# A change to a kernel

A Trainium2 kernel in Tile for eight cores. Each change is traced through the code before it is run; then its result is given, and at the end why.

## The inputs

From the reference program:

~~~python
kernel_name = 'mk_adj_ffn_d1_adj_r2_23b90b'
~~~

The reference program's inputs, by name, type and shape, before any split over the cores:

~~~text
x: bfloat16 [3327, 128]
adj: bfloat16 [3327, 3327]
L0_gnn_gat_W: bfloat16 [3, 128, 128]
L0_gnn_gat_a: bfloat16 [3, 256, 1]
L0_gnn_edge_Wih: bfloat16 [384, 128]
L0_gnn_edge_Whh: bfloat16 [384, 128]
L0_gnn_edge_bih: bfloat16 [384]
L0_gnn_edge_bhh: bfloat16 [384]
L0_gnn_node_Wih: bfloat16 [384, 128]
L0_gnn_node_Whh: bfloat16 [384, 128]
L0_gnn_node_bih: bfloat16 [384]
L0_gnn_node_bhh: bfloat16 [384]
L0_ffn_Wr: bfloat16 [128, 8]
L0_ffn_br: bfloat16 [8]
L0_ffn_ln_g: bfloat16 [8, 128]
L0_ffn_ln_b: bfloat16 [8, 128]
L0_ffn_W1: bfloat16 [8, 128, 512]
L0_ffn_b1: bfloat16 [8, 512]
L0_ffn_W2: bfloat16 [8, 512, 128]
L0_ffn_b2: bfloat16 [8, 128]
~~~

## The kernel

This version passes the check below. Parts that the changes do not touch are left out, as marked.

~~~python
import ml_dtypes
import numpy as np
import concourse.bass as bass
from concourse import mybir
N = 3327
D = 128
NC = 8
L = 416
Q = 104
KT = 26
NE = 8
H = 512
NH = 3
EPS = 1e-5
LO = 71.0
TOP = 70.0
RNG = LO + TOP
HB = 70.0
CUT = RNG - 16.0
HTOP = 80.0
F32 = mybir.dt.float32
BF = mybir.dt.bfloat16
U32 = mybir.dt.uint32
I32 = mybir.dt.int32
AF = mybir.ActivationFunctionType
OP = mybir.AluOpType
AX = mybir.AxisListType
PARTS = ((0, 2), (2, 4))
def input_shard_spec():
    return {}
# ... lines 31 to 54 left out
def _general(tc, ins, out, cdram):
    nc = tc.nc
    x, adj = ins["x"], ins["adj"]
    V, S, T_ = nc.vector, nc.scalar, nc.tensor
    B, W, LT = Q, N + 1, N - 128 * (KT - 1)
    table = nc.dram_tensor("scores_tab", [6, W], F32)
    with tc.sbuf_pool(name="g_sb", bufs=1) as gp, tc.psum_pool(name="g_ps", bufs=1) as pp:
        def ft(shape, name, dt=F32):
            return gp.tile(shape, dt, name="g_" + name)
        def pt():
            return pp.tile([128, 512], F32, name="g_pt", tag="pt", bufs=2)
        def ptb():
            return pp.tile([128, 1024], BF, name="g_ptb", tag="ptb", bufs=1)
        def pa(i):
            return pp.tile([128, 512], F32, name="g_pa%d" % i, tag="pa%d" % i, bufs=1)
# ... lines 70 to 78 left out
        def turn(dst, src, np_, nf):
            p = pt()
            T_.transpose(p[0:nf, 0:np_], src, idf[0:np_, 0:np_])
            V.tensor_copy(dst, p[0:nf, 0:np_])
        def norm(dst, src, np_, nm):
            st = ft([np_, 6], "st" + nm)
            m = ft([np_, 2], "m" + nm)
            V.bn_stats(st[:], src)
            V.bn_aggr(m[:], st[:])
            S.activation(m[:, 1:2], m[:, 1:2], AF.Sqrt, bias=epsc[0:np_, :])
            V.reciprocal(m[:, 1:2], m[:, 1:2])
            V.tensor_scalar(dst, src, m[:, 0:1], m[:, 1:2], OP.subtract, OP.mult)
# ... lines 91 to 118 left out
        G = ft([128, KT, 12], "G")
# ... lines 120 to 139 left out
        at, c = {}, 0
        for k, n in vecs:
            src = ins[k][:].rearrange("(g d) -> g d", d=D) if n == 3 else ins[k][:, :].rearrange("e (c d) -> (e c) d", d=D)
            nc.sync.dma_start(out=rowb[0:n, :], in_=src)
            V.tensor_copy(rowf[0:n, :], rowb[0:n, :])
# ... lines 145 to 168 left out
        A = ft([B, W], "A", BF)
# ... lines 170 to 172 left out
        def load(r0):
            nc.sync.dma_start(out=A[:, 0:N], in_=adj[bass.ds(r0, B), :])
            V.tensor_tensor(dt_[:], A[:, bass.ds(r0, B)], eye, OP.mult)
            V.tensor_reduce(de[:], dt_[:], AX.X, OP.add)
            V.tensor_tensor(A[:, bass.ds(r0, B)], A[:, bass.ds(r0, B)], off, OP.mult)
        def tile_T(t):
            p = ptb()
            T_.transpose(p[:, 0:B], A[:, t * 128:(t + 1) * 128], idb[0:B, 0:B])
            return p
# ... lines 182 to 302 left out
def kernel(tc, ins, outs):
# ... lines 304 to 306 left out
    V, S, G, T_ = nc.vector, nc.scalar, nc.gpsimd, nc.tensor
# ... lines 308 to 310 left out
    with tc.sbuf_pool(name="const", bufs=1) as cp, \
         tc.sbuf_pool(name="big", bufs=1) as bp, \
         tc.sbuf_pool(name="work", bufs=2) as wp, \
         tc.psum_pool(name="ps", bufs=1) as pp:
        tp_tags, tp_n = ['tp', 'py'], [0]
        def tpt():
            tp_n[0] += 1
            return pp.tile([128, 1024], BF, tag=tp_tags[tp_n[0] % len(tp_tags)], bufs=1, name="tp")
        def mm():
            return pp.tile([128, 512], F32, tag="mm", bufs=2, name="mm")
        def bigt():
            return pp.tile([128, 2048], BF, tag="big", bufs=2, name="bigt")
        def big():
            return pp.tile([128, 2, 512], F32, tag="big", bufs=2, name="big")
        NM = max(T1 - T0 for T0, T1 in PARTS) * Q
        ct = cp.tile([128, 628], BF, name="ct")
        epsc = cp.tile([128, 3], F32, name="epsc")
        scr = cp.tile([128, 1], F32, name="scr")
        iof = cp.tile([128, 128], BF, name="iof")
        ist = bp.tile([128, 128, KT], BF, name="ist", tag="W2")
        G.iota(iof[:], pattern=[[1, 128]], base=1, channel_multiplier=0, allow_small_or_imprecise_dtypes=True)
        xs = bp.tile([128, KT, D], BF, name="xs", tag="xs")
        A = bp.tile([Q, 4, N + 1], BF, name="A", tag="A")
# ... lines 334 to 339 left out
        sa = cp.tile([6, D], BF, name="sa")
        gw = cp.tile([D, NH, D], BF, name="gw")
# ... lines 342 to 349 left out
        sm = cp.tile([28, D], BF, name="sm")
        xl = cp.tile([Q, 4, D], BF, name="xl")
# ... lines 352 to 357 left out
        for T in range(4):
            n = Q if T < 3 else Q - 8
            nc.sync.dma_start(out=A[0:n, T, 0:N], in_=adj[bass.ds(r0 + T, n, 4), :])
        nc.sync.dma_start(out=xl[0:96].rearrange("q t d -> q (t d)"),
# ... lines 362 to 367 left out
        for k in ("edge_Wih", "edge_Whh", "node_Wih", "node_Whh"):
            gru_n[k] = cp.tile([D, 3, D], BF, name="n_" + k)
# ... lines 370 to 375 left out
        dg = cp.tile([1, Q, 4], BF, name="dg")
# ... lines 377 to 382 left out
        W1 = bp.tile([D, NE, H], BF, name="W1")
        nc.sync.dma_start(out=W1[:], in_=ins["L0_ffn_W1"][:, :, :].rearrange("e d h -> d e h"))
        b2 = cp.tile([NE, D], BF, name="b2")
        nc.sync.dma_start(out=b2[:], in_=ins["L0_ffn_b2"][:, :])
        wr = cp.tile([D, NE], BF, name="wr")
        nc.sync.dma_start(out=wr[:], in_=ins["L0_ffn_Wr"][:, :])
        br = cp.tile([Q, NE], BF, name="br")
        nc.sync.dma_start(out=br[:], in_=ins["L0_ffn_br"][:].partition_broadcast(Q))
        idb = ct[:, 0:128]
        idf = cp.tile([128, 128], F32, name="idf")
        selu = cp.tile([128, NH], F32, name="selu")
        iot = cp.tile([Q, NE], F32, name="iot")
        onesb = cp.tile([128, 128], BF, name="onesb")
        G.memset(onesb[:], 1.0)
        Gs = cp.tile([128, KT, 32], BF, name="Gs")
        G.memset(Gs[:], 0.0)
        wS = cp.tile([128, KT, 32], BF, name="wS")
        G.memset(wS[:], 0.0)
        onr = cp.tile([1, 128], BF, name="onr")
        G.memset(onr[:], 1.0)
        def stats(src, st, ts):
            for t in ts:
                V.bn_stats(st[:, t, :], src(t))
        def mean_var(st, parts, n, mu, vv, nm):
            dm = cp.tile([parts, n], F32, name=nm + "dm")
            V.tensor_tensor(mu, st[:, :, 1], st[:, :, 4], OP.add)
            V.tensor_tensor(dm[:], st[:, :, 1], st[:, :, 4], OP.subtract)
            V.tensor_tensor(vv, st[:, :, 2], st[:, :, 5], OP.add)
            V.tensor_scalar(mu, mu, 0.5, None, OP.mult)
            V.scalar_tensor_tensor(dm[:], dm[:], 0.25, dm[:], OP.mult, OP.mult)
            V.scalar_tensor_tensor(vv, vv, 1.0 / D, dm[:], OP.mult, OP.add)
        def rsqrt(y, v, shape, nm):
            t = cp.tile(shape, F32, name=nm + "nt")
            V.tensor_scalar(y.bitcast(I32), v.bitcast(I32), -0.5, float(0x5F1FFFF9), OP.mult, OP.add)
            for a, b in ((-0.703952253, 0.703952253 * 2.38924456), (-0.5, 1.5)):
                V.tensor_tensor(t[:], y, y, OP.mult)
                V.scalar_tensor_tensor(t[:], t[:], a, v, OP.mult, OP.mult)
                V.scalar_tensor_tensor(y, t[:], b, y, OP.add, OP.mult)
        def split3(dst, src, shape, nm):
            r1 = cp.tile(shape, F32, name=nm + "r1")
            V.tensor_copy(dst(0), src)
            V.tensor_tensor(r1[:], src, dst(0), OP.subtract)
            V.tensor_copy(dst(1), r1[:])
            V.tensor_tensor(dst(2), r1[:], dst(1), OP.subtract)
        AT = bp.tile([128, KT, L], BF, name="AT")
        P = bp.tile([128, KT, L], BF, name="P", tag="P")
        xT = bp.tile([D, KT, 128], BF, name="xT", tag="xT")
        mu = cp.tile([128, KT], F32, name="mu")
        rs = cp.tile([128, KT], F32, name="rs")
        ast = cp.tile([128, KT, 6], F32, name="ast")
        def undiag(T):
            dsl = A[:, T, bass.ds(pid_v * L + T, Q, 4)]
            V.tensor_tensor(dsl, dsl, ct[0:Q, 369:473], OP.mult)
        def transA(T, copy8):
            Ar = A[:, T, :].rearrange("q (p t) -> q t p", t=KT)
            p = bigt()
            for i in range(18):
                o = (i // 9) * 1024 + (i % 9) * Q
                T_.transpose(p[:, o:o + Q], Ar[:, i, :], idb[0:Q, 0:Q])
            S.copy(AT[:, 0:18, T * Q:(T + 1) * Q].rearrange("p (b t) q -> p b t q", b=2),
                   p[:].rearrange("p (b n) -> p b n", b=2)[:, :, 0:9 * Q].rearrange("p b (t q) -> p b t q", q=Q))
            p = tpt()
            for i in range(8):
                T_.transpose(p[:, i * Q:(i + 1) * Q], Ar[:, 18 + i, :], idb[0:Q, 0:Q])
            copy8(AT[:, 18:26, T * Q:(T + 1) * Q], p[:, 0:8 * Q].rearrange("p (t q) -> p t q", q=Q))
        def mask(T):
            c = slice(T * Q, (T + 1) * Q)
            V.tensor_scalar(P[:, 18:26, c], AT[:, 18:26, c], 0.0, None, OP.is_gt)
            V.tensor_scalar(P[:, 0:18, c], AT[:, 0:18, c], 0.0, None, OP.is_gt)
        E_ = mybir.EngineType
        mr = tc.manual_schedule(engines={E_.PE, E_.DVE, E_.Activation})
        mr.__enter__()
        hs = bp.tile([128, D + 5, KT], BF, name="hs", tag="hs")
# ... lines 456 to 470 left out
        saT = cp.tile([128, 6], BF, name="saT")
        gwT = cp.tile([D, NH, D], BF, name="gwT")
        S.copy(saT[:], p[:, 0:6])
        S.copy(gwT[:].rearrange("p a b -> p (a b)"), p[:, 128:128 + NH * D])
        transA(0, S.copy)
        p = mm()
        for h in range(NH):
            T_.matmul(p[:, h:h + 1], gwT[:, h, :], saT[:, 2 * h:2 * h + 1], start=True, stop=True)
        wa = cp.tile([D, NH], F32, name="wa")
        wr1 = cp.tile([D, NH], F32, name="wr1")
        waS = cp.tile([D, 9], BF, name="waS")
        cs = cp.tile([128, NH], F32, name="cs")
# ... lines 483 to 496 left out
        transA(1, S.copy)
        p9 = mm()
        T_.matmul(p9[:, 0:9], onesb[:, :], waS[:], start=True, stop=True)
        pg = mm()
        for t in range(KT):
            T_.matmul(pg[:, 9 * t:9 * t + 9], xT[:, t, :], waS[:], start=True, stop=True)
        S.activation(rs[:], rs[:], AF.Sqrt, bias=epsc[:, 0:1])
        mask(0)
        gt = cp.tile([128, KT, NH], F32, name="gt")
        gm = cp.tile([128, KT, NH], F32, name="gm")
        gr1 = cp.tile([128, KT, NH], F32, name="gr1")
# ... lines 508 to 524 left out
        mask(3)
        ps = mm()
        pu = mm()
        us = wp.tile([128, L], F32, name="us", bufs=1)
        el = cp.tile([NH, Q, 4], F32, name="el")
        def score(T0, T1):
            for t in range(KT):
                g = t % 4
                T_.matmul(ps[32 * g:32 * g + 32, T0 * Q:T1 * Q], Gs[:, t, :], P[:, t, T0 * Q:T1 * Q],
                          start=(t < 4), stop=(t >= KT - 4), tile_position=(0, 32 * g), skip_group_check=True)
        def gather(T0, T1):
            c0, c1 = T0 * Q, T1 * Q
            S.copy(us[:, c0:c1], ps[:, c0:c1])
            T_.matmul(pu[0:NH, c0:c1], selu[:], us[:, c0:c1], start=True, stop=True)
            S.copy(el[:, :, T0:T1].rearrange("h q t -> h t q"), pu[0:NH, c0:c1].rearrange("h (t q) -> h t q", q=Q))
        sp = tpt()
        T_.transpose(sp[:, 0:28], sm[:, :], idb[0:28, 0:28])
        smT = cp.tile([128, 28], F32, name="smT")
        Ce = cp.tile([D, NE, D], BF, name="Ce")
        def make_Ce(e):
            S.activation(Ce[:, e, 0:D - 1], ct[:, 137:264], AF.Copy, scale=smT[:, e:e + 1])
            S.copy(Ce[:, e, D - 1:D], smT[:, 8 + e:9 + e])
# ... lines 547 to 555 left out
        atd = nc.dram_tensor("adj_cols", [128 * KT, L], BF)
# ... lines 557 to 559 left out
        bias = cp.tile([D, 8], F32, name="bias")
# ... lines 561 to 565 left out
        whA = bp.tile([128, 4, D, KT], BF, name="whA", tag="A")
        ngs = cp.tile([128, 9], F32, name="ngs")
# ... lines 568 to 570 left out
        def negatives_s(i0, i1):
            for i in range(i0, i1):
                S.activation(junk_s, AT[:, 2 * i:2 * i + 2, :], AF.Relu, scale=-1.0, accum_out=ngs[:, i:i + 1])
        def negatives_v(i):
            V.tensor_scalar(junk_v, AT[:, 10 + 4 * i:14 + 4 * i, :], 0.0, 0.0, OP.min, OP.add,
                            accum_out=ngs[:, 5 + i:6 + i])
        negatives_s(0, 2)
        ev = cp.tile([128, NH, KT], F32, name="ev")
# ... lines 579 to 583 left out
        xc = bp.tile([128, D, KT], BF, name="xc", tag="xc")
        rsb = cp.tile([128, KT], BF, name="rsb")
        def centre(d0, d1):
            G.tensor_tensor(xc[:, d0:d1, :], xs[:, :, d0:d1].rearrange("p t d -> p d t"),
                            mu[:].unsqueeze(1).broadcast_to([128, d1 - d0, KT]), OP.subtract)
            V.tensor_tensor(hs[:, d0:d1, :], xc[:, d0:d1, :], rsb[:].unsqueeze(1).broadcast_to([128, d1 - d0, KT]), OP.mult)
# ... lines 590 to 593 left out
        def gru_w(k):
            p = tpt()
            for g in range(3):
                T_.transpose(p[:, g * D:(g + 1) * D], gru_n[k][:, g, :], idb)
            gruT[k] = cp.tile([D, 3, D], BF, name="t_" + k)
            S.copy(gruT[k][:].rearrange("p a b -> p (a b)"), p[:, 0:3 * D])
        W1p = bp.tile([D, NE, H], BF, name="W1p")
        def w1_mm(e0):
            p = big()
            for i in range(2):
                T_.matmul(p[:, i, :], Ce[:, e0 + i, :], W1[:, e0 + i, :], start=True, stop=True)
            return p
        def w1_cp(e0, p):
            S.copy(W1p[:, e0:e0 + 2, :], p[:])
            add_b1(e0, e0 + 2)
        def add_b1(e0, e1):
            G.dma_start(out=W1p[127:128, e0:e1, :], in_=ins["L0_ffn_b1"][e0:e1, :].unsqueeze(0), accum_op=OP.add)
        wp0 = w1_mm(0)
        ks = ("edge_Wih", "edge_Whh", "node_Wih", "node_Whh")
        nsb = cp.tile([D, L], BF, name="nsb")
        def neighbour_sums(T0, T1, ps, ts):
            c = slice(T0 * Q, T1 * Q)
            n = (T1 - T0) * Q
            for t in ts:
                T_.matmul(ps[:, 0:n], hs[:, 0:D, t], AT[:, t, c], start=(t == 0), stop=(t == KT - 1))
                if t == KT - 1:
                    S.copy(nsb[:, c], ps[:, 0:n])
        pns = pp.tile([128, 512], F32, tag="tp", bufs=1, name="pns")
        neighbour_sums(0, 4, pns, range(0, 6))
        mx = cp.tile([128, NH], F32, name="mx")
        mg = cp.tile([NH, 1], F32, name="mg")
        ex = cp.tile([128, 2, NH, KT], F32, name="ex")
        wE = cp.tile([128, 6, KT], BF, name="wE")
        wR = cp.tile([128, NH, KT], BF, name="wR")
        mk = cp.tile([128, KT], F32, name="mk")
        cu = cp.tile([128, KT], F32, name="cu")
        cb_ = cp.tile([128, 1], BF, name="cb")
        po = cp.tile([128, KT], BF, name="po")
        wh0 = bp.tile([128, D, KT], BF, name="wh0", tag="xT")
# ... lines 633 to 636 left out
        V.tensor_reduce(mx[:], ev[:], AX.X, OP.min)
        p = mm()
        T_.transpose(p[0:NH, 0:128], mx[:], idf[:])
        V.tensor_reduce(mg[:], p[0:NH, 0:128], AX.X, OP.min)
        neighbour_sums(0, 4, pns, range(6, 9))
        p = mm()
        T_.matmul(p[:, 0:NH], mg[:].broadcast_to([NH, 128]), idf[0:NH, 0:NH], start=True, stop=True)
        neighbour_sums(0, 4, pns, range(9, 22))
# ... lines 645 to 651 left out
        def make_wh(h):
            V.tensor_tensor(whs[h], xc[:], wR[:, h:h + 1, :].broadcast_to([128, D, KT]), OP.mult)
# ... lines 654 to 658 left out
        negatives_v(1)
        ps = mm()
        for t in range(KT):
            g = t % 4
            T_.matmul(ps[32 * g:32 * g + 32, 0:L], wS[:, t, :], P[:, t, :],
                      start=(t < 4), stop=(t >= KT - 4), tile_position=(0, 32 * g), skip_group_check=True)
        dsb = cp.tile([128, L], BF, name="dsb")
# ... lines 666 to 671 left out
        poff = pp.tile([128, 512], F32, tag="py", bufs=1, name="poff")
# ... lines 673 to 678 left out
        def dens():
            p = mm()
            for w in range(2):
                for T in range(4):
                    T_.matmul(p[0:12, 128 * w:128 * w + Q], ct[:, 273 + 12 * (4 * w + T):285 + 12 * (4 * w + T)],
                              dsb[:, T * Q:(T + 1) * Q], start=(T == 0), stop=(T == 3))
            return p
        def high(pn, h, c0, n):
            T_.matmul(pn[:, 1, 0:n], whi[:, h, :], ATs[:, c0:c0 + n], start=True, stop=True)
        def numer(h, c0, n, mids={}, hi=True):
            pn = big()
            for t in range(KT):
                for f in mids.get(t, ()):
                    f()
                T_.matmul(pn[:, 0, 0:n], whs[h][:, :, t], AT[:, t, c0:c0 + n], start=(t == 0), stop=(t == KT - 1))
            if hi:
                high(pn, h, c0, n)
            return pn
        rB = cp.tile([D, NH, 2, L], BF, name="rB")
        def spread(h):
            for w in range(2):
                pr = mm()
                for T in range(4):
                    k = 4 * h + T
                    T_.matmul(pr[:, T * Q:(T + 1) * Q], idb[0:12, k:k + 1].broadcast_to([12, 128]), rb[:, w, :],
                              start=True, stop=True)
                S.copy(rB[:, h, w, :], pr[:, 0:L])
        def scaled(h, pn, T0, T1):
            n = (T1 - T0) * Q
            nr = wp.tile([D, 2, n], BF, name="nr%d" % h, tag="nr%d" % h, bufs=1)
            V.tensor_tensor(nr[:], pn[:, :, 0:n], rB[:, h, :, T0 * Q:T1 * Q], OP.mult)
            return nr
        def support(nrs, n, pe):
            for h in range(NH):
                for w in range(2):
                    T_.matmul(pe[:, 0:n], gw[:, h, :], nrs[h][:, w, :],
                              start=(h + w == 0), stop=(h == NH - 1 and w == 1))
            es = wp.tile([D, n], BF, name="es", tag="es")
            V.tensor_copy(es[:], pe[:, 0:n])
            return es
# ... lines 719 to 722 left out
        def mid0():
            box["d"] = dens()
        pn0 = numer(0, T0 * Q, n0, {13: [mid0]}, hi=False)
        p = box["d"]
        dd = cp.tile([12, 2, Q], F32, name="dd")
        sel = cp.tile([12, Q], F32, name="selm")
        ds = cp.tile([12, Q], F32, name="dsel")
        rb = cp.tile([12, 2, Q], BF, name="rb")
# ... lines 731 to 740 left out
        ATs = cp.tile([128, L], BF, name="ATs")
        whi = cp.tile([128, NH, D], BF, name="whi")
        ph_ = pp.tile([128, 512], F32, tag="py", bufs=1, name="ph_")
        for t in range(KT):
            T_.matmul(ph_[:, 0:D + 5], Sel[:, :, t], hs[:, :, t], start=(t == 0), stop=(t == KT - 1))
        hi = cp.tile([128, D + 5], F32, name="hi")
        S.copy(hi[:], ph_[:, 0:D + 5])
        sloti = cp.tile([128, 1], U32, name="sloti")
# ... lines 749 to 759 left out
        mul = cp.tile([Q, 4], F32, name="mul")
        rsl = cp.tile([Q, 4], F32, name="rsl")
        vl = cp.tile([Q, 4], F32, name="vl")
        lst = cp.tile([Q, 4, 6], F32, name="lst")
# ... lines 764 to 767 left out
        hl = cp.tile([Q, 4, D], F32, name="hl")
# ... lines 769 to 773 left out
        W2 = bp.tile([D, NE, 4 * D], BF, name="W2", tag="W2")
        nc.sync.dma_start(out=W2[:], in_=ins["L0_ffn_W2"][:, :, :].rearrange("e (p c) d -> p e (c d)", c=4))
        p = mm()
        T_.matmul(p[:, 0:L], onr[:], dg[:].rearrange("o q t -> o t q"), start=True, stop=True)
        dB = cp.tile([D, L], F32, name="dB")
        S.copy(dB[:], p[:, 0:L])
        p = mm()
        for T in range(4):
            T_.transpose(p[:, T * Q:(T + 1) * Q], hl[:, T, :], idf[0:Q, 0:Q])
        hT = cp.tile([D, L], F32, name="hT")
        hTb = cp.tile([D, L], BF, name="hTb")
        S.copy(hT[:], p[:, 0:L])
        S.copy(hTb[:], p[:, 0:L])
        p = tpt()
        for T in range(4):
            T_.transpose(p[:, T * Q:(T + 1) * Q], xl[:, T, :], idb[0:Q, 0:Q])
        xlT = cp.tile([D, L], BF, name="xlT")
        S.copy(xlT[:], p[:, 0:L])
        def hn_half(kind, b):
            p = mm()
            T_.matmul(p[:, 0:L], gruT[kind + "_Whh"][:, 2, :], hTb[:], start=True, stop=True)
            hn = cp.tile([D, L], F32, name=kind + "hn")
            S.activation(hn[:], p[:, 0:L], AF.Identity, bias=bias[:, b + 3:b + 4], scale=0.5)
            return hn
        def gru(kind, b, hn, src, c0, cn, bank):
            cl = slice(c0, c0 + cn)
            tg = []
            for g in range(2):
                p = bank()
                T_.matmul(p[:, 0:cn], gruT[kind + "_Whh"][:, g, :], hTb[:, cl], start=True, stop=False)
                T_.matmul(p[:, 0:cn], gruT[kind + "_Wih"][:, g, :], src, start=False, stop=True)
                t = wp.tile([D, NM], F32, name="mgate%d" % g, bufs=2)
                S.activation(t[:, 0:cn], p[:, 0:cn], AF.Tanh, bias=bias[:, b + g:b + g + 1], scale=0.5)
                tg.append(t)
            p = bank()
            T_.matmul(p[:, 0:cn], gruT[kind + "_Wih"][:, 2, :], src, start=True, stop=True)
            rn = wp.tile([D, NM], F32, name="mrn", bufs=2)
            V.scalar_tensor_tensor(rn[:, 0:cn], tg[0][:, 0:cn], 1.0, hn[:, cl], OP.add, OP.mult)
            V.tensor_tensor(rn[:, 0:cn], p[:, 0:cn], rn[:, 0:cn], OP.add)
            n = wp.tile([D, NM], F32, name="mnn", bufs=2)
            S.activation(n[:, 0:cn], rn[:, 0:cn], AF.Tanh, bias=bias[:, b + 2:b + 3])
            q = wp.tile([D, NM], F32, name="zd", bufs=2)
            V.tensor_tensor(q[:, 0:cn], hT[:, cl], n[:, 0:cn], OP.subtract)
            V.scalar_tensor_tensor(q[:, 0:cn], tg[1][:, 0:cn], 1.0, q[:, 0:cn], OP.add, OP.mult)
            return n[:, 0:cn], q[:, 0:cn]
        hn_e = hn_half("edge", 0)
        hn_n = hn_half("node", 4)
        X0 = cp.tile([D, L], F32, name="X0")
        def edge(T0, T1, bank):
            cl = slice(T0 * Q, T1 * Q)
            n, q = gru("edge", 0, hn_e, nsb[:, cl], T0 * Q, (T1 - T0) * Q, bank)
            V.scalar_tensor_tensor(X0[:, cl], q, 0.5, n, OP.mult, OP.add)
            V.tensor_tensor(X0[:, cl], X0[:, cl], dB[:, cl], OP.mult)
            V.tensor_tensor(X0[:, cl], X0[:, cl], xlT[:, cl], OP.add)
        ab = [0]
        def bank():
            ab[0] += 1
            return pp.tile([128, 512], F32, tag=("tp", "py")[ab[0] % 2], bufs=1, name="bank")
        pn2 = numer(2, T0 * Q, n0)
        nrs.append(scaled(2, pn2, *PARTS[0]))
        es0 = support(nrs, n0, bank())
        edge(T0, T1, mm)
        dH = cp.tile([D, L], F32, name="dH")
        S.mul(dH[:], dB[:], 0.5)
        wrf = cp.tile([D, NE], F32, name="wrf")
        V.tensor_copy(wrf[:], wr[:])
        p = mm()
        T_.matmul(p[:, 0:NE], onesb[:, :], wr[:], start=True, stop=True)
        csr = cp.tile([128, NE], F32, name="csr")
        V.tensor_copy(csr[:], p[:, 0:NE])
        def middle_a(pt, es, bank):
            T0, T1 = PARTS[pt]
            nT, c0, n_ = T1 - T0, T0 * Q, (T1 - T0) * Q
            cl = slice(c0, c0 + n_)
            tg = []
            for g in (0, 1):
                p = bank()
                T_.matmul(p[:, 0:n_], gruT["node_Whh"][:, g, :], hTb[:, cl], start=True, stop=False)
                T_.matmul(p[:, 0:n_], gruT["node_Wih"][:, g, :], es[:], start=False, stop=True)
                t = wp.tile([D, n_], F32, name="mgate%d" % g, bufs=2)
                S.activation(t, p[:, 0:n_], AF.Tanh, bias=bias[:, 4 + g:5 + g], scale=0.5)
                tg.append(t)
            p = bank()
            T_.matmul(p[:, 0:n_], gruT["node_Wih"][:, 2, :], es[:], start=True, stop=True)
            rn = wp.tile([D, NM], F32, name="mrn", bufs=2)[:, 0:n_]
            V.scalar_tensor_tensor(rn, tg[0], 1.0, hn_n[:, cl], OP.add, OP.mult)
            V.tensor_tensor(rn, p[:, 0:n_], rn, OP.add)
            n = wp.tile([D, NM], F32, name="mnn", bufs=2)[:, 0:n_]
            S.activation(n, rn, AF.Tanh, bias=bias[:, 6:7])
            zd = wp.tile([D, NM], F32, name="zd", bufs=2)[:, 0:n_]
            V.scalar_tensor_tensor(zd, tg[1], 1.0, dH[:, cl], OP.add, OP.mult)
            zc = wp.tile([D, NM], F32, name="zc", bufs=2)[:, 0:n_]
            V.tensor_tensor(zc, zd, hT[:, cl], OP.mult)
            V.tensor_tensor(zd, dB[:, cl], zd, OP.subtract)
            V.tensor_tensor(zc, zc, X0[:, cl], OP.add)
            x1T = wp.tile([D, n_], F32, name="x1T", tag="x1T")
            V.tensor_tensor(x1T[:], zd, n, OP.mult)
            V.tensor_tensor(x1T[:], x1T[:], zc, OP.add)
            return x1T
        mhalf = cp.tile([Q, 4, 2], F32, name="mhalf")
        G.memset(mhalf[:], -0.5)
        def middle_b(pt, x1T):
            T0, T1 = PARTS[pt]
            nT, n_ = T1 - T0, (T1 - T0) * Q
            px = mm()
            for i in range(nT):
                T_.transpose(px[0:Q, i * D:(i + 1) * D], x1T[:, i * Q:(i + 1) * Q], idf[:])
            for i in range(nT):
                T_.matmul(px[0:Q, 400 + i * NE:400 + (i + 1) * NE], x1T[:, i * Q:(i + 1) * Q], wrf[:], start=True, stop=True)
            vv = cp.tile([Q, nT, 2], F32, name="vv_%d" % pt)
            nst = cp.tile([Q, nT, 6], F32, name="nst%d" % pt)
            mva = cp.tile([Q, nT, 2], F32, name="mva%d" % pt)
            for t in range(nT):
                V.bn_stats(nst[:, t, :], px[0:Q, t * D:(t + 1) * D])
            for t in range(nT):
                V.bn_aggr(mva[:, t, :], nst[:, t, :])
            mu2 = mva[:, :, 0]
            V.tensor_scalar(vv[:, :, 1], mva[:, :, 1], 1.0 + EPS, EPS * EPS, OP.mult, OP.add)
            V.tensor_scalar(vv[:, :, 0], mva[:, :, 1], EPS, None, OP.add)
            rr = cp.tile([Q, nT, 2], F32, name="rr_%d" % pt)
            G.tensor_tensor(rr[:], vv[:], mhalf[:, 0:nT, :], OP.pow)
            vv = rr
            xn = wp.tile([Q, nT, D], BF, name="xn", tag="xn")
            G.memset(xn[:, :, D - 1:D], 1.0)
            for i in range(nT):
                V.tensor_scalar(xn[:, i, 0:D - 1], px[0:Q, i * D:(i + 1) * D - 1], mva[:, i, 0:1], vv[:, i, 1:2],
                                OP.subtract, OP.mult)
            p = pp.tile([128, 1024], BF, tag="mm", bufs=2, name="mmt")
            for i in range(nT):
                T_.transpose(p[:, i * Q:(i + 1) * Q], xn[:, i, :], idb[0:Q, 0:Q])
            xnT = wp.tile([D, n_], BF, name="xnT", tag="xnT")
            S.copy(xnT[:], p[:, 0:n_])
            sh = [Q, nT, NE]
            lg = wp.tile(sh, F32, name="lg", tag="lg")
            lm = wp.tile(sh, F32, name="lm", tag="lm")
            V.tensor_tensor(lm[:], mu2.unsqueeze(2).broadcast_to(sh), csr[0:Q, :].unsqueeze(1).broadcast_to(sh), OP.mult)
            V.tensor_tensor(lg[:], px[0:Q, 400:400 + nT * NE].rearrange("q (t e) -> q t e", e=NE), lm[:], OP.subtract)
            V.tensor_tensor(lg[:], lg[:], vv[:, :, 0:1].broadcast_to(sh), OP.mult)
            V.tensor_tensor(lg[:], lg[:], br[:].unsqueeze(1).broadcast_to(sh), OP.add)
            x1 = wp.tile([Q, nT, D], F32, name="x1", tag="x1")
            V.tensor_copy(x1[:].rearrange("q t d -> q (t d)"), px[0:Q, 0:nT * D])
            return xnT, x1, lg
        def gates(pt, xnT, x1, lg):
            T0, T1 = PARTS[pt]
            nT, n_ = T1 - T0, (T1 - T0) * Q
            sh = [Q, nT, NE]
            m8 = wp.tile([Q, nT, 8], F32, name="m8", tag="m8")
            i8 = wp.tile([Q, nT, 8], U32, name="i8", tag="i8")
            for i in range(nT):
                V.max(m8[:, i, :], lg[:, i, :])
                V.max_index(i8[:, i, :], m8[:, i, :], lg[:, i, :])
            i2 = wp.tile([Q, nT, 2], F32, name="i2", tag="i2")
            V.tensor_copy(i2[:], i8[:, :, 0:2])
            ww = wp.tile([Q, nT, 2], F32, name="ww", tag="ww")
            V.tensor_tensor(ww[:, :, 0], m8[:, :, 0], m8[:, :, 1], OP.subtract)
            S.activation(ww[:, :, 0], ww[:, :, 0], AF.Tanh, scale=0.5)
            V.tensor_scalar(ww[:, :, 1], ww[:, :, 0], -0.5, 0.5, OP.mult, OP.add)
            V.tensor_scalar(ww[:, :, 0], ww[:, :, 0], 0.5, 0.5, OP.mult, OP.add)
            gts = wp.tile(sh, F32, name="gts", tag="gts")
            gt2 = wp.tile(sh, F32, name="gt2", tag="gt2")
            for i, dst in ((0, gts), (1, gt2)):
                V.tensor_tensor(dst[:], iot[:].unsqueeze(1).broadcast_to(sh), i2[:, :, i:i + 1].broadcast_to(sh), OP.is_equal)
                V.tensor_tensor(dst[:], dst[:], ww[:, :, i:i + 1].broadcast_to(sh), OP.mult)
            V.tensor_tensor(gts[:], gts[:], gt2[:], OP.add)
            return xnT, gts, x1
        def b2_term(pt, gts):
            T0, T1 = PARTS[pt]
            nT, n_ = T1 - T0, (T1 - T0) * Q
            gb = wp.tile([Q, nT, NE], BF, name="gb", tag="gb")
            V.tensor_copy(gb[:], gts[:])
            p = pp.tile([128, 1024], BF, tag="mm", bufs=2, name="mmt")
            for i in range(nT):
                T_.transpose(p[0:NE, i * Q:(i + 1) * Q], gb[:, i, :], idb[0:Q, 0:Q])
            gT = wp.tile([NE, n_], BF, name="gT", tag="gT")
            V.tensor_copy(gT[:], p[0:NE, 0:n_])
            p = mm()
            for i in range(nT):
                T_.matmul(p[0:Q, i * D:(i + 1) * D], gT[:, i * Q:(i + 1) * Q], b2[:], start=True, stop=True)
            return p
        def experts(pt, xnT, gts, acc, pb):
            T0, T1 = PARTS[pt]
            nT, n_ = T1 - T0, (T1 - T0) * Q
            cb = min(4, 512 // n_)
            nb = min(2, 4 // cb)
            mine = cp.tile([Q, nT * D + 2], BF, name="mine%d" % pt)
            if pt == 0:
                V.tensor_copy(mine[:, nT * D:nT * D + 2], odd[0:Q, :].broadcast_to([Q, 2]))
            nc_ = cb * nb
            def up(e):
                Wv = W1p[:, e, :].rearrange("d (p c) -> d c p", c=4)
                ges = []
                for c0 in range(0, 4, nc_):
                    ge = wp.tile([D, nc_, n_], BF, name="ge", tag="ge%d_%d" % (pt, c0))
                    p = big()
                    for i in range(nc_):
                        o = (i % cb) * n_
                        T_.matmul(p[:, i // cb, o:o + n_], Wv[:, c0 + i, :], xnT[:], start=True, stop=True)
                    S.activation(ge[:].rearrange("p (a b) n -> p a (b n)", a=nb), p[:, 0:nb, 0:cb * n_], AF.Gelu)
                    ges += [ge[:, i, :] for i in range(nc_)]
                return ges
            def down(e, ges):
                py = pp.tile([128, 512], F32, tag=("py", "tp")[e % 2], bufs=1, name="py")
                for i in range(nT):
                    for c in range(4):
                        T_.matmul(py[0:Q, i * D:(i + 1) * D], ges[c][:, i * Q:(i + 1) * Q], W2[:, e, c * D:(c + 1) * D],
                                  start=(c == 0), stop=(c == 3))
                if e == 5:
                    af = acc[:].rearrange("q t d -> q (t d)")
                    V.tensor_tensor(af, af, pb[0:Q, 0:nT * D], OP.add)
                for i in range(nT):
                    dst = mine[:, i * D:(i + 1) * D] if e == NE - 1 else acc[:, i, :]
                    V.scalar_tensor_tensor(dst, py[0:Q, i * D:(i + 1) * D], gts[:, i, e:e + 1], acc[:, i, :],
                                           OP.mult, OP.add)
            prev = up(0)
            for e in range(1, NE):
                cur = up(e)
                down(e - 1, prev)
                prev = cur
            down(NE - 1, prev)
            return mine
        ov = out[0:7 * L, :].rearrange("(r q t) d -> q r (t d)", q=Q, t=4)
        ov7 = out[7 * L:N - 3, :].rearrange("(q t) d -> q (t d)", t=4)
        ove = out[N - 3:N, :].rearrange("(q t) d -> q (t d)", q=1)
        def deliver(pt, mine):
            T0, T1 = PARTS[pt]
            w_ = (T1 - T0) * D + (2 if pt == 0 else 0)
            every = bp.tile([Q, NC, w_], BF, name="every%d" % pt, tag=("xc", "P")[pt])
            with tc.collective(replica_groups=[list(range(NC))], shared_outs=[every[:]], sems=1) as cc:
                (recv,) = cc.sems
                inc = cc.remote_dma_broadcast_einops(every[:], mine[:, 0:w_], remote_sem=recv,
                                                     repeat="R q f -> S q R f")
                cc.wait_inc(recv, inc, acquire=[every[:]])
            cs_ = slice(T0 * D, T1 * D)
            nc.sync.dma_start(out=ov[:, :, cs_], in_=every[:, 0:7, 0:(T1 - T0) * D])
            nc.scalar.dma_start(out=ov7[:, cs_], in_=every[0:Q - 1, 7, 0:(T1 - T0) * D])
            w = (min(T1, 3) - T0) * D
            if w:
                nc.scalar.dma_start(out=ove[:, T0 * D:T0 * D + w], in_=every[Q - 1:Q, 7, 0:w])
            return every
        x1 = middle_a(0, es0, bank)
        for e in range(2, NE):
            p = mm()
            T_.matmul(p[:], Ce[:, e, :], W1[:, e, :], start=True, stop=True)
            S.copy(W1p[:, e, :], p[:])
        add_b1(2, NE)
        m0 = middle_b(0, x1)
        T0, T1 = PARTS[1]
        n1 = (T1 - T0) * Q
        nrs = []
        edge(T0, T1, bank)
        for h in range(NH):
            pn = numer(h, T0 * Q, n1)
            nrs.append(scaled(h, pn, T0, T1))
        es1 = support(nrs, n1, bank())
        x1 = middle_a(1, es1, bank)
        m0 = gates(0, *m0)
        m1 = middle_b(1, x1)
        m0 += (b2_term(0, m0[1]),)
        m1 = gates(1, *m1)
        m1 += (b2_term(1, m1[1]),)
        neg = cp.tile([128, 2], F32, name="neg")
        V.tensor_reduce(neg[:, 0:1], ngs[:, 0:5], AX.X, OP.add)
        V.tensor_reduce(neg[:, 1:2], ngs[:, 5:9], AX.X, OP.add)
        V.tensor_tensor(neg[:, 0:1], neg[:, 0:1], neg[:, 1:2], OP.subtract)
        V.tensor_reduce(neg[:, 1:2], ex[:, 0], AX.XY, OP.max)
        V.tensor_scalar(neg[:, 0:1], neg[:, 0:1], 0.0, None, OP.is_gt)
        V.tensor_scalar(neg[:, 1:2], neg[:, 1:2], RNG + HB + HTOP, None, OP.is_gt)
        V.tensor_tensor(neg[:, 0:1], neg[:, 0:1], neg[:, 1:2], OP.add)
        V.tensor_reduce(neg[:, 1:2], po[:], AX.X, OP.max)
        V.tensor_scalar(neg[:, 1:2], neg[:, 1:2], 128.5, None, OP.is_gt)
        odd = cp.tile([128, 1], F32, name="odd")
        V.tensor_tensor(neg[:, 0:1], neg[:, 0:1], neg[:, 1:2], OP.add)
        negb = cp.tile([128, 1], BF, name="negb")
        V.tensor_copy(negb[:], neg[:, 0:1])
        p = mm()
        T_.matmul(p[:, 0:1], onesb[:], negb[:], start=True, stop=True)
        V.tensor_scalar(odd[:], p[:, 0:1], 0.0, None, OP.is_gt)
        f0 = experts(0, *m0)
        ev0 = deliver(0, f0)
        f1 = experts(1, *m1)
        fl = cp.tile([1, 1], F32, name="fl")
        fi = cp.tile([1, 1], I32, name="fi")
        V.tensor_reduce(fl[:], ev0[0:1, :, (PARTS[0][1] - PARTS[0][0]) * D], AX.X, OP.max)
        V.tensor_copy(fi[:], fl[:])
        deliver(1, f1)
        flag = nc.values_load(fi[0:1, 0:1], min_val=0, max_val=1)
    with tc.If(flag != 0):
        _general(tc, ins, out, cdram)
~~~

## The check

Each version is built for the chip and then run in the instruction-level simulator with its race detector on. The run must end, and the outputs must be finite and agree with the reference within bounds. A version can fail by a data race, a semaphore race, a deadlock, NaN or inf, wrong values, a read of memory that it has not written, or a refusal by the build. The simulator fills memory that was never written with NaN and refuses most reads of bytes that still belong to an earlier tile. Tile gives a tile its slot at its first write; tiles of one tag take their slots in the order in which the code first writes them, while other ready work may be reordered; a deadlock over slots is found when the kernel is built.

## Change 1, to the kernel above

~~~diff
--- before.py
+++ after.py
@@ -972,7 +972,8 @@
                     ges += [ge[:, i, :] for i in range(nc_)]
                 return ges
             def down(e, ges):
-                py = pp.tile([128, 512], F32, tag=("py", "tp")[e % 2], bufs=1, name="py")
+                tag = ("py", "tp", "mm")[e % 3]
+                py = pp.tile([128, 512], F32, tag=tag, bufs=2 if tag == "mm" else 1, name="py")
                 for i in range(nT):
                     for c in range(4):
                         T_.matmul(py[0:Q, i * D:(i + 1) * D], ges[c][:, i * Q:(i + 1) * Q], W2[:, e, c * D:(c + 1) * D],
~~~

### Trace

1. The diff has one hunk, in `down(e, ges)`. The tag of `py` changes from `("py", "tp")[e % 2]` to `("py", "tp", "mm")[e % 3]`, and `bufs` becomes 2 when the tag is "mm". Shape stays [128, 512] F32, one 2 KiB bank. Tags by e for 0..7: py, tp, mm, py, tp, mm, py, tp. No semaphores, indices or operands change.

2. Is the tile itself legal? `mm()` declares [128, 512] F32, tag "mm", bufs=2. The bf16 "mmt" tiles of [128, 1024] are also 2048 bytes per partition. The new `py` has the same size and the same `bufs`, so no bank is added. The matmuls write `py[0:Q, i * D:(i + 1) * D]`, i = 0..1, columns 0..255, which fits one bank. VectorE reads one PSUM tensor in `V.scalar_tensor_tensor(dst, py..., gts..., acc...)`; `gts` and `acc` are in SBUF. The operands are fine.

3. Do "py" and "tp" behave at the new rotation? Each has one slot: e=0 and e=3 share py, e=1 and e=4 share tp. e=0's reader is the V accumulate in `down(0)`, which nothing of e=3 holds up. That part closes, since the reads of e=0 depend only on earlier work.

4. Which "mm" tiles are live when experts(0) starts? In code order the last ones are: `px` of `middle_b(1, x1)`, its "mmt", then `b2_term(0, ...)` with "mmt" and `p = mm()` returned (call it pb0), then `b2_term(1, ...)` with "mmt" and `p = mm()` returned (pb1), then `p = mm()` for `odd`. After them, new in this version, come py of e=2 and e=5 in experts(0) and the same in experts(1).

5. How long do pb0 and pb1 live? Their only reader is in `down`: `if e == 5:` followed by `V.tensor_tensor(af, af, pb[0:Q, 0:nT * D], OP.add)`. pb0 is read in experts(0) at e=5; pb1 is read in experts(1) at e=5. The "mmt" tile of each b2_term dies earlier at `V.tensor_copy(gT[:], p[0:NE, 0:n_])`.

6. With two slots, a possible placement is pb0 in slot 1, "mmt" of b2_term(1) in slot 0, then pb1 in slot 0 once that copy is done. Both slots are now held. The `odd` matmul `T_.matmul(p[:, 0:1], onesb[:], negb[:], ...)` then needs a slot that first frees when pb0 is read. Does that already block the passing code? Its experts(0) PSUM tiles through e=5 use only "py", "tp" and "big", and `odd` feeds only columns `nT * D:nT * D + 2` of `mine0`, which the accumulation into `acc` does not need. So ready work can run ahead to the pb0 add, which frees a slot for `odd`. This needs reordering at that point; where the `mr` schedule ends is left out, but the passing kernel's success is consistent with it.

7. Can py of e=2 get a slot in the new version? Its first write is in `down(2, ...)`, and in code order it follows pb0, pb1 and the `odd` tile. First writes within the tag keep that order, so pb0 and pb1 must both have been placed before it. Slots 0 and 1 are then pb0 and pb1 until one is released.

8. What does pb0's release need? The add at e=5 reads and writes `acc` through `af`. `acc[:, i, :]` is written at e=0, 1, 2, 3, 4 in sequence, each step reading the preceding value. The e=2 step reads `py` of e=2. So the release of pb0 depends on e=2's accumulate, which depends on e=2's matmuls, which need an "mm" slot, which needs the release of pb0.

9. Could pb1's release break the loop instead? It is read in experts(1) at e=5, after experts(1)'s own py at e=2, another "mm" tile, which is first written after experts(0)'s e=2 and e=5 tiles. That path also leads back to the blocked allocation. Reordering does not help, since the links are data dependences on `acc` and the tag's first-write order.

10. Other places: `pb` reads, `mine`, `deliver` and the final flag are unchanged. A stale read or bank overlap would require the slot to be handed out while pb0 is live, which the allocator does not do.

11. Forecast: the cycle py(e=2) → slot of pb0 → add at e=5 → `acc` from e=2 is certain on every schedule, with the `odd` tile waiting ahead in the same queue. The slot deadlock is found when the kernel is built, ahead of any numerical result.

Verdict before the run: it deadlocks (chance of passing: 3 in 100).

### Result

The version deadlocked.

~~~text
concourse.bass_interp.DeadlockException: Deadlock detected!
Tile ge_1449 (needed by I-1455, InstActivation from kernel.py::971) is waiting for a slot of tag 'ge0_0' of pool 'work' (bufs=2); all of that tag's slots are held by ge_1377, ge_1431.
Tile big_1507 (needed by I-1508, InstMatmult from kernel.py::970) is waiting for a slot of tag 'big' (without tag= or offset=, a tile's tag is its name) of pool 'ps' (bufs=2); all of that tag's slots are held by big_1450, big_1469.
Tile mm_1347 (needed by I-1348, InstMatmult from kernel.py::1050) is waiting for a slot of tag 'mm' (without tag= or offset=, a tile's tag is its name) of pool 'ps' (bufs=2); all of that tag's slots are held by mm_1300, mm_1330.
If the tiles on a line above must be live at the same time, raise bufs= for their tag or give some of them another tag.
Core 0, ins I-1349, InstTensorScalarPtr from kernel.py::1051 deadlocked waiting for instruction I-1348, InstMatmult from kernel.py::1050 to complete in instruction I-1349
Core 0, ins I-1351, InstTensorCopy from kernel.py::960 deadlocked waiting for instruction I-1349, InstTensorScalarPtr from kernel.py::1051 to complete in instruction I-1351
Core 0, ins I-1403, InstMatmult from kernel.py::979 deadlocked waiting for instruction I-1348, InstMatmult from kernel.py::1050 to start in instruction I-1403
Core 0, ins I-1404, InstMatmult from kernel.py::979 deadlocked waiting for instruction I-1403, InstMatmult from kernel.py::979 to start in instruction I-1404
Core 0, ins I-1404, InstMatmult from kernel.py::979 deadlocked waiting for instruction I-1348, InstMatmult from kernel.py::1050 to start in instruction I-1404
Core 0, ins I-1405, InstMatmult from kernel.py::979 deadlocked waiting for instruction I-1404, InstMatmult from kernel.py::979 to start in instruction I-1405
Core 0, ins I-1407, InstMatmult from kernel.py::979 deadlocked waiting for instruction I-1406, I
~~~

## Trying a fix

Steps 7 and 8 found it: `mm_1347`, wanted by `I-1348` at line 1050, is the `odd` tile; `mm_1300` and `mm_1330` are pb0 and pb1. The repair must release both before the experts start, so each `b2_term` adds its product to `acc` itself, without new memory.

~~~diff
--- before.py
+++ after.py
@@ -937,5 +937,5 @@
             V.tensor_tensor(gts[:], gts[:], gt2[:], OP.add)
             return xnT, gts, x1
-        def b2_term(pt, gts):
+        def b2_term(pt, gts, acc):
             T0, T1 = PARTS[pt]
             nT, n_ = T1 - T0, (T1 - T0) * Q
@@ -950,6 +950,7 @@
             for i in range(nT):
                 T_.matmul(p[0:Q, i * D:(i + 1) * D], gT[:, i * Q:(i + 1) * Q], b2[:], start=True, stop=True)
-            return p
-        def experts(pt, xnT, gts, acc, pb):
+            af = acc[:].rearrange("q t d -> q (t d)")
+            V.tensor_tensor(af, af, p[0:Q, 0:nT * D], OP.add)
+        def experts(pt, xnT, gts, acc):
             T0, T1 = PARTS[pt]
             nT, n_ = T1 - T0, (T1 - T0) * Q
@@ -979,7 +980,4 @@
                         T_.matmul(py[0:Q, i * D:(i + 1) * D], ges[c][:, i * Q:(i + 1) * Q], W2[:, e, c * D:(c + 1) * D],
                                   start=(c == 0), stop=(c == 3))
-                if e == 5:
-                    af = acc[:].rearrange("q t d -> q (t d)")
-                    V.tensor_tensor(af, af, pb[0:Q, 0:nT * D], OP.add)
                 for i in range(nT):
                     dst = mine[:, i * D:(i + 1) * D] if e == NE - 1 else acc[:, i, :]
@@ -1030,7 +1028,7 @@
         m0 = gates(0, *m0)
         m1 = middle_b(1, x1)
-        m0 += (b2_term(0, m0[1]),)
+        b2_term(0, m0[1], m0[2])
         m1 = gates(1, *m1)
-        m1 += (b2_term(1, m1[1]),)
+        b2_term(1, m1[1], m1[2])
         neg = cp.tile([128, 2], F32, name="neg")
         V.tensor_reduce(neg[:, 0:1], ngs[:, 0:5], AX.X, OP.add)
~~~

Each "mm" tile now ends at a VectorE read that needs no later "mm" tile, so `odd` and `py` of e=2 and e=5 get slots in order. No tile is added and both PSUM and SBUF totals stay. The float32 sum takes the b2 term first, which changes only rounding. The remaining risk is a second slot cycle in the "ge" or "big" tags, but their waits look like consequences of the first. Chance of passing: 91 in 100.

The patched version passed the check.

The run confirms that moving both adds into `b2_term` cures the fault, though it ran on no chip. The rotation stays; the accumulates of e = 0 to 4 no longer can precede the b2 add. "must release both" is false: freeing pb0 alone before the experts breaks the cycle. "Each "mm" tile now ends at a VectorE read" is false too: `S.copy(xnT[:], p[:, 0:n_])` reads one. The second call's move was not tested alone.

## Why change 1 failed

By the stated Tile rule, first writes of one tag keep code order, so a tile that asks for a slot also waits for every tile of its tag ahead of it, here pb0, pb1 and `odd`. Before the change `down` drew only on "py" and "tp". The accumulates of e = 0 to 4 could therefore reach the add that freed pb0, while `odd` waited.

On a chip. The build stops while the instructions are being ordered, so no program exists and nothing reaches a chip.

The trace in hindsight. Steps 7 and 8 hold and decided the case. Step 6 left open how far work may be reordered, since the end of `mr` is not printed. The message settles this: counting ids forward from `mm_1347` makes `ge_1377` the tile of e=2 and `ge_1431` that of e=5. Both are held in a two-slot tag, so the tiles of e=3 and e=4 between them were released while `down(2)` stood still.

To carry over. When a loop's PSUM tile moves to a shared tag, list the tiles holding that tag's slots and those queued ahead. Then check whether every reader that would free a slot depends, directly or through other work, on an iteration that needs the new tile.
